# A change to a kernel

A Trainium2 kernel in Tile for eight cores. Each change is traced through the code before it is run; then its result is given, and at the end why.

## The inputs

From the reference program:

~~~python
kernel_name = 'mk_flamingo_gated_d2_seqx_r4_d8367a'
~~~

The reference program's inputs, by name, type and shape, before any split over the cores:

~~~text
x: bfloat16 [16, 128, 512]
ctx_2048: bfloat16 [16, 128, 512]
g_xattn: bfloat16 [2]
g_ffn: bfloat16 [2]
L0_xattn_Wq: bfloat16 [512, 128]
L0_xattn_Wkv: bfloat16 [1024, 128]
L0_xattn_Wout: bfloat16 [128, 512]
L0_xattn_bout: bfloat16 [128]
L0_ffn_gate_w: bfloat16 [8, 512]
L0_ffn_w1: bfloat16 [8, 512, 2048]
L0_ffn_b1: bfloat16 [8, 2048]
L0_ffn_w2: bfloat16 [8, 2048, 512]
L0_ffn_b2: bfloat16 [8, 512]
L1_ffn_gamma: bfloat16 [512]
L1_ffn_beta: bfloat16 [512]
L1_ffn_mu: bfloat16 [512, 16, 128]
L1_ffn_scale: bfloat16 [1]
L1_ffn_W1: bfloat16 [16, 512, 128]
L1_ffn_b1: bfloat16 [16, 128]
L1_ffn_W2: bfloat16 [16, 128, 512]
L1_ffn_b2: bfloat16 [16, 512]
~~~

## The kernel

This version passes the check below. Parts that the changes do not touch are left out, as marked.

~~~python
import math
import numpy as np
import concourse.bass as bass
import concourse.tile as tile
from concourse import mybir
from concourse.libnrt import PhysicalAddress, logical_to_physical_core_id
from concourse.kernels.custom_comms.operand import get_peer_info
from concourse.masks import make_identity
F32 = mybir.dt.float32
BF = mybir.dt.bfloat16
U32 = mybir.dt.uint32
AF = mybir.ActivationFunctionType
OP = mybir.AluOpType
AX = mybir.AxisListType
GROUPS = [list(range(8))]
SH = ("core_a", "core_b", "hbm")
def input_shard_spec():
    return {"x": (SH, None, None), "ctx_2048": (SH, None, None)}
def kernel(tc, ins, outs):
    nc = tc.nc
    out = outs[0]
    PE, DVE, ACT, POOL = nc.tensor, nc.vector, nc.scalar, nc.gpsimd
    order = mybir.DependencyInfo(mybir.DependencyClass.NoSync, mybir.DependencyReason.DATA)
    phase = {"load": None, "insts": []}
    def after(later, earlier):
        tc.add_manual_dep(later.ins, earlier.ins.name, order, reason="table order")
    def act(*args, **kw):
        i = ACT.activation(*args, **kw)
        if phase["load"] is not None:
            after(i, phase["load"])
        phase["insts"].append(i)
        return i
    def table(name):
        i = ACT.preload_act_table_set(name)
        for e in phase["insts"]:
            after(i, e)
        if phase["load"] is not None:
            after(i, phase["load"])
        phase["load"], phase["insts"] = i, []
# ... lines 40 to 47 left out
    ):
        def big():
            return ps.tile([128, 2, 512], F32, name="big")
        def accum():
            return pa.tile([128, 512], F32, name="accum")
        def accumT():
            return pa.tile([128, 1024], BF, name="accumT", tag="accum")
        def small():
            return po.tile([128, 512], F32, name="small")
        def smallT():
            return po.tile([128, 1024], BF, name="smallT", tag="small")
        xb = [per.tile([128, 512], BF, name="xb%d" % b) for b in range(2)]
        ctx = [per.tile([128, 512], BF, name="ctx%d" % b) for b in range(2)]
        ap_cm = tc.sbuf_pool(name="ap", bufs=1)
        ap = ap_cm.__enter__()
        wq_n = ap.tile([128, 4, 128], BF, name="wq_n")
        wkv_n = ap.tile([128, 8, 128], BF, name="wkv_n")
        nc.sync.dma_start(out=xb[0][:], in_=ins["x"][0])
        gg = per.tile([128, 4], BF, name="gg")
# ... lines 67 to 71 left out
        ident = per.tile([128, 128], BF, name="ident")
        make_identity(nc, ident[:])
        ln2_20 = 20.0 * math.log(2.0)
        cst = per.tile([128, 4], F32, name="cst")
# ... lines 76 to 79 left out
        tg = per.tile([128, 4], F32, name="tg")
        act(tg[:], gg[:], AF.Tanh)
        table("natural_log_exp_and_others")
        ones32 = per.tile([128, 128], F32, name="ones32")
        DVE.memset(ones32[:], 1.0)
        onesr = per.tile([128, 128], BF, name="onesr")
        DVE.memset(onesr[:], 1.0)
        vA = ap.tile([128, 2, 4, 8, 65], BF, name="vA")
        DVE.memset(vA[:, :, :, :, 64:65], 1.0)
        vC = per.tile([128, 2, 4, 8, 17], BF, name="vC")
# ... lines 90 to 92 left out
        wo_n = ap.tile([128, 512], BF, name="wo_n")
        nc.sync.dma_start(out=wo_n[:], in_=ins["L0_xattn_Wout"][:, :])
        bout = per.tile([128, 1], BF, name="bout")
        nc.sync.dma_start(out=bout[:], in_=ins["L0_xattn_bout"].rearrange("(p o) -> p o", o=1))
        gate_n = ap.tile([8, 512], BF, name="gate_n")
        nc.sync.dma_start(out=gate_n[:], in_=ins["L0_ffn_gate_w"][:, :])
        b1_n = ap.tile([128, 128], BF, name="b1_n")
# ... lines 100 to 105 left out
        hmask = per.tile([128, 2], F32, name="hmask")
        nc.sync.dma_start(out=hmask[:], in_=nc.inline_tensor(hm, "hmaskn")[:])
        bones32 = ap.tile([128, 128], F32, name="bones32")
        nc.sync.dma_start(out=bones32[:], in_=nc.inline_tensor(bo, "bonesn")[:])
        scb = per.tile([128, 1], BF, name="scb")
        nc.sync.dma_start(out=scb[:], in_=ins["L1_ffn_scale"][:].partition_broadcast(128))
        mu = per.tile([128, 4, 2048], BF, name="mu")
# ... lines 113 to 115 left out
        gam = per.tile([128, 512], BF, name="gam")
        nc.sync.dma_start(out=gam[:], in_=ins["L1_ffn_gamma"][:].partition_broadcast(128))
        bet = per.tile([128, 512], BF, name="bet")
        nc.sync.dma_start(out=bet[:], in_=ins["L1_ffn_beta"][:].partition_broadcast(128))
        b1bc = per.tile([128, 2048], BF, name="b1bc")
        nc.sync.dma_start(out=b1bc[:], in_=ins["L1_ffn_b1"].rearrange("e h -> (e h)").partition_broadcast(128))
        b2e = per.tile([16, 512], BF, name="b2e")
        nc.sync.dma_start(out=b2e[:], in_=ins["L1_ffn_b2"][:, :])
        W1 = per.tile([128, 4, 16, 128], BF, name="W1")
        for k in range(4):
            nc.sync.dma_start(out=W1[:, k], in_=ins["L1_ffn_W1"][:, k * 128:(k + 1) * 128, :].rearrange("e p h -> p e h"))
        def ln_stats(src, eps2=False):
            st = wk.tile([128, 6], F32, name="st")
            DVE.bn_stats(st[:], src)
            mv = wk.tile([128, 2], F32, name="mv")
            DVE.bn_aggr(mv[:], st[:])
            ve = wk.tile([128, 1], F32, name="ve")
            if eps2:
                DVE.tensor_scalar(ve[:], mv[:, 1:2], 1.0 + 1e-5, 1e-10, OP.mult, OP.add)
            else:
                DVE.tensor_scalar(ve[:], mv[:, 1:2], 1e-5, None, OP.add)
            return mv, ve
        def ln_rstd(ve):
            rs = wk.tile([128, 1], F32, name="rs")
            act(rs[:], ve[:], AF.Ln)
            act(rs[:], rs[:], AF.Exp, scale=-0.5)
            return rs
        def ln_apply(dst, src, mv, rs):
            DVE.tensor_scalar(dst, src, mv[:, 0:1], rs[:], OP.subtract, OP.mult)
        def copy(eng, dst, src):
            if eng is ACT:
                act(dst, src, AF.Copy)
            else:
                eng.tensor_copy(dst, src)
        xln = [ap.tile([128, 512], BF, name="xln%d" % b) for b in range(2)]
        mv0, ve0 = ln_stats(xb[0][:])
        WqT = ap.tile([128, 512], BF, name="WqT")
        WkvT = ap.tile([128, 1024], BF, name="WkvT")
# ... lines 154 to 171 left out
        qA = [[ap.tile([128, 512], BF, name="qA%d%d" % (b, h)) for h in range(4)] for b in range(2)]
        kA = [[ap.tile([128, 512], BF, name="kA%d%d" % (b, h)) for h in range(4)] for b in range(2)]
        def proj_k(b, hp, eng=DVE):
            p = small()
            PE.matmul(p[:], lhsT=WkvT[:, hp * 128:(hp + 1) * 128], rhs=ctx[b][:], start=True, stop=True)
            copy(eng, kA[b][hp][:], p[:])
        def proj_q(b, hp, eng=DVE):
            p = small()
            PE.matmul(p[:], lhsT=WqT[:, hp * 128:(hp + 1) * 128], rhs=xln[b][:], start=True, stop=True)
            copy(eng, qA[b][hp][:], p[:])
        def proj_v(b, jc, eng=DVE):
            p = small()
            PE.matmul(p[:], lhsT=ctx[b][:, jc * 128:(jc + 1) * 128], rhs=WkvT[:, 512:1024], start=True, stop=True)
            copy(eng, vA[:, b, jc, :, 0:64], p[:].rearrange("p (h d) -> p h d", h=8))
# ... lines 186 to 188 left out
        X = [per.tile([128, 512], F32, name="X%d" % b) for b in range(2)]
        x1T = per.tile([128, 4, 256], BF, name="x1T")
        lg = per.tile([128, 2, 8], F32, name="lg")
        v0 = per.tile([128, 4], F32, name="v0")
        gateT = per.tile([128, 4, 8], BF, name="gateT")
        gate32 = per.tile([128, 4, 8], F32, name="gate32")
        b1T = per.tile([128, 8, 16], F32, name="b1T")
        WoT = ap.tile([128, 4, 128], BF, name="WoT")
        gb = per.tile([128, 1], F32, name="gb")
        scf = per.tile([128, 1], F32, name="scf")
        bones = per.tile([128, 128], BF, name="bones")
        RA = per.tile([128, 2, 8, 4], F32, name="RA")
        RC = per.tile([128, 2, 4, 4, 2], F32, name="RC")
        RD = per.tile([128, 2, 17], F32, name="RD")
        xl1 = [per.tile([128, 512], BF, name="xl1%d" % b) for b in range(2)]
        kTE = per.tile([128, 2, 2, 512], BF, name="kTE")
        muss = per.tile([128, 16], F32, name="muss")
        def misc0():
            t = smallT()
            for i in range(4):
                PE.transpose(t[:, i * 128:(i + 1) * 128], wo_n[:, i * 128:(i + 1) * 128], ident[:])
            DVE.tensor_copy(WoT[:].rearrange("p a b -> p (a b)"), t[:, 0:512])
        def misc1():
            DVE.tensor_scalar(gb[:], bout[:], tg[:, 0:1], None, OP.mult)
            for b in range(2):
                POOL.tensor_scalar(X[b][:], xb[b][:], gb[:], None, OP.add)
            POOL.tensor_copy(bones[:], bones32[:])
            POOL.tensor_copy(scf[:], scb[:])
        def misc2():
            t = smallT()
            for i in range(4):
                PE.transpose(t[:, i * 8:(i + 1) * 8], gate_n[:, i * 128:(i + 1) * 128], ident[0:8, 0:8])
            DVE.tensor_copy(gateT[:].rearrange("p a b -> p (a b)"), t[:, 0:32])
            POOL.tensor_copy(gate32[:], gateT[:])
        def misc3():
            tb = smallT()
            PE.transpose(tb[:, 0:128], b1_n[:], ident[:])
            DVE.tensor_copy(b1T[:].rearrange("p a b -> p (a b)"), tb[:, 0:128])
        pc = {}
        def prepC0(b):
            t = smallT()
            for jc in range(4):
                PE.transpose(t[:, jc * 128:(jc + 1) * 128], ctx[b][:, jc * 128:(jc + 1) * 128], ident[:])
            DVE.tensor_copy(vC[:, b, :, :, 0:16], t[:, 0:512].rearrange("p (j h d) -> p j h d", j=4, h=8))
            sq = wk.tile([128, 32, 16], F32, name="sqc", tag="f32t")
            sv = sq[:].rearrange("p (j h) d -> p j h d", j=4)
            POOL.tensor_tensor(sv, vC[:, b, :, :, 0:16], vC[:, b, :, :, 0:16], OP.mult)
            pc[b] = sq
        def prepC0b(b):
            ss = wk.tile([128, 32], F32, name="ssc")
            DVE.tensor_reduce(ss[:], pc[b][:], axis=AX.X, op=OP.add)
            DVE.tensor_scalar(ss[:], ss[:], 1e-24, None, OP.max)
            pc[b] = ss
        def prepC1(b):
            ss = pc[b]
            act(ss[:], ss[:], AF.Ln, scale=float(2.0 ** 40))
            act(ss[:], ss[:], AF.Exp, scale=-0.5, bias=cst[:, 0:1])
            kT = wk.tile([128, 4, 8, 16], BF, name="kT")
            POOL.tensor_tensor(kT[:], vC[:, b, :, :, 0:16], ss[:].rearrange("p (j h) -> p j h", j=4).unsqueeze(3).to_broadcast([128, 4, 8, 16]), OP.mult)
            pc[b] = kT
        def prepC2(b):
            t2 = smallT()
            kTf = pc[b][:].rearrange("p j h d -> p (j h d)")
            for jc in range(4):
                PE.transpose(t2[:, jc * 128:(jc + 1) * 128], kTf[:, jc * 128:(jc + 1) * 128], ident[:])
            for par in range(2):
                DVE.tensor_scalar(kTE[:, b, par, :], t2[:, 0:512], hmask[:, par:par + 1], None, OP.mult)
        musq = {}
        def mu_sq(k):
            m = wk.tile([128, 2048], BF, name="musq")
            musq[k] = m
            for q in range(4):
                sl = slice(q * 512, (q + 1) * 512)
                POOL.tensor_tensor(m[:, sl], mu[:, k, sl], mu[:, k, sl], OP.mult)
        def mu_ss(k):
            pk = small()
            for e in range(16):
                PE.matmul(pk[:, e:e + 1], lhsT=musq[k][:, e * 128:(e + 1) * 128], rhs=onesr[:, 0:1], start=True, stop=True)
            if k == 0:
                DVE.tensor_copy(muss[:], pk[:, 0:16])
            else:
                DVE.tensor_tensor(muss[:], muss[:], pk[:, 0:16], OP.add)
        atA = [ap.tile([128, 4, 128], BF, name="atA%d" % i) for i in range(2)]
        aTs = [[ap.tile([128, 512], BF, name="aTs%d%d" % (b, h)) for h in range(4)] for b in range(2)]
        units = [(b, hp) for b in range(2) for hp in range(4)]
        pts = {}
        def S_A(u, jc):
            b, hp = units[u]
            if jc == 0:
                pts[u] = pp.tile([128, 4, 2, 512], BF, name="pT")
            s = big()
            for h in range(2):
                PE.matmul(s[:, h, :], lhsT=kA[b][hp][h * 64:(h + 1) * 64, jc * 128:(jc + 1) * 128], rhs=qA[b][hp][h * 64:(h + 1) * 64, :], start=True, stop=True)
            act(pts[u][:, jc], s[:], AF.Exp)
        oo = {}
        def AV_A(u, h):
            b, hp = units[u]
            oo[u, h] = accum()
            ov = oo[u, h][:, 0:260].rearrange("p (i d) -> p i d", i=4)
            for it in range(4):
                for jc in range(4):
                    PE.matmul(ov[:, it, :], lhsT=pts[u][:, jc, h, it * 128:(it + 1) * 128], rhs=vA[:, b, jc, 2 * hp + h, :], start=(jc == 0), stop=(jc == 3))
            r = RA[:, b, 2 * hp + h, :].unsqueeze(2)
            DVE.reciprocal(r, ov[:, :, 64:65])
            DVE.tensor_tensor(atA[u % 2][:, :, h * 64:(h + 1) * 64], ov[:, :, 0:64], r.to_broadcast([128, 4, 64]), OP.mult)
        def N_A(u):
            b, hp = units[u]
            t = smallT()
            for it in range(4):
                PE.transpose(t[:, it * 128:(it + 1) * 128], atA[u % 2][:, it, :], ident[:])
            DVE.tensor_copy(aTs[b][hp][:], t[:, 0:512])
        st = {}
        def O_A(b, h0, h1):
            if h0 == 0:
                oo["acc", b] = small()
            acc = oo["acc", b]
            for hp in range(h0, h1):
                PE.matmul(acc[:], lhsT=WoT[:, hp, :], rhs=aTs[b][hp][:], start=(hp == 0), stop=(hp == 3))
            if h1 == 4:
                DVE.scalar_tensor_tensor(X[b][:], acc[:], tg[:, 0:1], X[b][:], OP.mult, OP.add)
                st[b] = ln_stats(X[b][:])
        def L_A0(b):
            st["rs", b] = ln_rstd(st[b][1])
        def L_A1(b):
            ln_apply(xl1[b][:], X[b][:], st[b][0], st["rs", b])
        def V_A(b):
            p = small()
            for k in range(4):
                PE.matmul(p[:, k:k + 1], lhsT=xl1[b][:, k * 128:(k + 1) * 128], rhs=onesr[:, 0:1], start=True, stop=True)
            if b == 0:
                DVE.tensor_copy(v0[:], p[:, 0:4])
            else:
                DVE.tensor_tensor(v0[:], v0[:], p[:, 0:4], OP.add)
        def T_A(b):
            t = smallT()
            for k in range(4):
                PE.transpose(t[:, k * 128:(k + 1) * 128], xl1[b][:, k * 128:(k + 1) * 128], ident[:])
            DVE.tensor_copy(x1T[:, :, b * 128:(b + 1) * 128], t[:, 0:512].rearrange("p (k n) -> p k n", k=4))
        def G_A(b):
            l = small()
            for k in range(4):
                PE.matmul(l[:, 0:8], lhsT=x1T[:, k, b * 128:(b + 1) * 128], rhs=gateT[:, k, :], start=(k == 0), stop=(k == 3))
            DVE.tensor_copy(lg[:, b, :], l[:, 0:8])
# ... lines 332 to 385 left out
        mine = per.tile([1, 8], F32, name="mine")
        DVE.tensor_copy(mine[:], sl[0:1, 0:8])
        every = per.tile([1, 8, 8], F32, name="every")
# ... lines 389 to 401 left out
        tot = per.tile([1, 8], F32, name="tot")
        DVE.tensor_reduce(tot[:], every[:].rearrange("p r e -> p e r"), axis=AX.X, op=OP.add)
        mx = per.tile([1, 8], F32, name="mx")
        DVE.max(mx[:], tot[:])
        idx = per.tile([1, 8], U32, name="idx")
        DVE.max_index(idx[:], mx[:], tot[:])
        for b in range(2):
            prepC0b(b)
            prepC1(b)
        table("gelu_apprx_tanh_and_others")
        ap_cm.__exit__(None, None, None)
        tail = []
        with tc.sbuf_pool(name="ew", bufs=1, reuse_waits="tile") as ew:
            w1s = ew.tile([128, 2, 4, 2048], BF, name="w1s")
            w2s = ew.tile([128, 2, 16, 512], BF, name="w2s")
            b2s = ew.tile([128, 2, 512], BF, name="b2s")
            b1s = ew.tile([128, 2, 16], F32, name="b1s")
            lsel = ew.tile([128, 2, 2], F32, name="lsel")
            evs = [nc.sync.value_load(idx[0:1, k:k + 1], min_val=0, max_val=7) for k in range(2)]
            for k in range(2):
                w1v = ins["L0_ffn_w1"][bass.ds(evs[k], 1), :, :].rearrange("o (k p) f -> p (o k) f", p=128)
                for fq in range(4):
                    nc.sync.dma_start(out=w1s[:, k, :, fq * 512:(fq + 1) * 512], in_=w1v[:, :, fq * 512:(fq + 1) * 512])
            for k in range(2):
                w2v = ins["L0_ffn_w2"][bass.ds(evs[k], 1), :, :].rearrange("o (c p) d -> p (o c) d", p=128)
                for fq in range(2):
                    nc.sync.dma_start(out=w2s[:, k, fq * 8:(fq + 1) * 8, :], in_=w2v[:, fq * 8:(fq + 1) * 8, :])
            for k in range(2):
                nc.sync.dma_start(out=b2s[:, k:k + 1, :], in_=ins["L0_ffn_b2"][bass.ds(evs[k], 1), :].partition_broadcast(128))
            for k in range(2):
                vv = DVE.value_load(idx[0:1, k:k + 1], min_val=0, max_val=7)
                DVE.tensor_copy(b1s[:, k:k + 1, :], b1T[:, bass.ds(vv, 1), :])
                DVE.tensor_copy(lsel[:, :, k:k + 1], lg[:, :, bass.ds(vv, 1)])
            dif = ew.tile([128, 2, 1], F32, name="dif")
            DVE.tensor_tensor(dif[:], lsel[:, :, 1:2], lsel[:, :, 0:1], OP.subtract)
            th = ew.tile([128, 2, 1], F32, name="th")
            act(th[:], dif[:], AF.Tanh, scale=0.5)
            rw = ew.tile([128, 2, 2], F32, name="rw")
            DVE.tensor_scalar(rw[:, :, 1:2], th[:], 0.5, 0.5, OP.mult, OP.add)
# ... lines 441 to 444 left out
            hT = ew.tile([128, 2, 16, 256], BF, name="hT")
            def H_B(k, c4):
                p = big()
                pv = p[:].rearrange("p a (c n) -> p (a c) n", c=2)
                for c in range(4):
                    f = c4 * 4 + c
                    for d in range(4):
                        PE.matmul(pv[:, c, :], lhsT=w1s[:, k, d, f * 128:(f + 1) * 128], rhs=x1T[:, d, :], start=(d == 0), stop=(d == 3))
                for c in range(4):
                    f = c4 * 4 + c
                    act(hT[:, k, f, :], pv[:, c, :], AF.Gelu_apprx_tanh, bias=b1s[:, k, f:f + 1])
            yt = {}
            def Y_B(k, b, f0, f1):
                if f0 == 0:
                    yt[k, b] = accum()
                y = yt[k, b]
                for f in range(f0, f1):
                    PE.matmul(y[:], lhsT=hT[:, k, f, b * 128:(b + 1) * 128], rhs=w2s[:, k, f, :], start=(f == 0), stop=(f == 15))
                if f1 == 16:
                    DVE.scalar_tensor_tensor(X[b][:], y[:], rw[:, b, k:k + 1], X[b][:], OP.mult, OP.add)
            for k in range(2):
                for c4 in range(4):
                    H_B(k, c4)
            for b in range(2):
                prepC2(b)
            mu_ss(2)
            mu_ss(3)
            DVE.tensor_scalar(muss[:], muss[:], 1e-24, None, OP.max)
            rmu = per.tile([128, 16], F32, name="rmu")
            for b in range(2):
                for k in range(2):
                    DVE.scalar_tensor_tensor(X[b][:], b2s[:, k, :], rw[:, b, k:k + 1], X[b][:], OP.mult, OP.add)
            table("natural_log_exp_and_others")
            act(rmu[:], muss[:], AF.Ln, scale=float(2.0 ** 40))
            act(rmu[:], rmu[:], AF.Exp, scale=-0.5, bias=cst[:, 0:1])
            DVE.tensor_scalar(rmu[:], rmu[:], scf[:], None, OP.mult)
            Y_B(0, 0, 0, 16)
            Y_B(1, 0, 0, 16)
            qn = [per.tile([128, 512], BF, name="qn%d" % b) for b in range(2)]
            atC = [per.tile([128, 4, 4, 2, 16], BF, name="atC%d" % b) for b in range(2)]
            qc = {}
            def Q_C0(b):
                qc[b, "st"] = ln_stats(X[b][:])
            def Q_C1(b):
                qc[b, "rs"] = ln_rstd(qc[b, "st"][1])
                if b == 0:
                    Q_C1b(b)
            def Q_C1b(b):
                xl = wk.tile([128, 512], BF, name="xl")
                ln_apply(xl[:], X[b][:], qc[b, "st"][0], qc[b, "rs"])
                sq = wk.tile([128, 512], BF, name="sq")
                DVE.tensor_tensor(sq[:], xl[:], xl[:], OP.mult)
                qc[b] = xl, sq
            def Q_C2(b):
                xl, sq = qc[b]
                ss = small()
                PE.matmul(ss[:], lhsT=bones[:], rhs=sq[:], start=True, stop=True)
                sc = wk.tile([128, 512], F32, name="scq", tag="f32t")
                DVE.tensor_scalar(sc[:], ss[:], 1e-24, None, OP.max)
                qc[b] = xl, sc
            def Q_C3(b):
                xl, sc = qc[b]
                act(sc[:], sc[:], AF.Ln, scale=float(2.0 ** 40))
                rq = wk.tile([128, 512], F32, name="rq", tag="f32t")
                act(rq[:], sc[:], AF.Exp, scale=-0.5, bias=cst[:, 2:3])
                qc[b] = xl, rq
                if b == 0:
                    Q_C3b(b)
            def Q_C3b(b):
                xl, rq = qc[b]
                DVE.tensor_tensor(qn[b][:], xl[:], rq[:], OP.mult)
# ... lines 516 to 522 left out
            def S_C(b, v, jc):
                par, g2 = v // 2, v % 2
                if jc == 0:
                    pts[b, v] = pp.tile([128, 4, 2, 512], BF, name="pT")
                s = big()
                for u in range(2):
                    g = g2 * 2 + u
                    PE.matmul(s[:, u, :], lhsT=kTE[g * 32:(g + 1) * 32, b, par, jc * 128:(jc + 1) * 128], rhs=qn[b][g * 32:(g + 1) * 32, :], start=True, stop=True, tile_position=(g * 32, 0))
                act(pts[b, v][:, jc], s[:], AF.Exp)
            def AV_C(b, v, u):
                par, g2 = v // 2, v % 2
                if u == 0:
                    oo[b, v] = accum()
                ov = oo[b, v][:, 0:136].rearrange("p (i h d) -> p i h d", i=4, h=2)
                h = 2 * (g2 * 2 + u) + par
                for it in range(4):
                    for jc in range(4):
                        PE.matmul(ov[:, it, u, :], lhsT=pts[b, v][:, jc, u, it * 128:(it + 1) * 128], rhs=vC[:, b, jc, h, :], start=(jc == 0), stop=(jc == 3))
                if u == 1:
                    r = RC[:, b, v, :, :].unsqueeze(3)
                    DVE.reciprocal(r, ov[:, :, :, 16:17])
                    DVE.tensor_tensor(atC[b][:, :, g2 * 2:g2 * 2 + 2, par, :], ov[:, :, :, 0:16], r.to_broadcast([128, 4, 2, 16]), OP.mult)
            def O_C(b):
                t = smallT()
                af = atC[b][:].rearrange("p i g q d -> p i (g q d)")
                for it in range(4):
                    PE.transpose(t[:, it * 128:(it + 1) * 128], af[:, it, :], ident[:])
                DVE.scalar_tensor_tensor(X[b][:], t[:, 0:512], tg[:, 1:2], X[b][:], OP.mult, OP.add)
            cu = [(b, v) for b in range(2) for v in range(4)]
            def C_unit(i, f0=(), f1=()):
                for h, fl in ((0, f0), (1, f1)):
                    if i < 8:
                        S_C(*cu[i], 2 * h)
                        S_C(*cu[i], 2 * h + 1)
                    if i > 0:
                        AV_C(*cu[i - 1], h)
                    for f in fl:
                        f()
            C_unit(0, [lambda: Y_B(1, 1, 5, 9)], [lambda: Y_B(1, 1, 9, 13)])
            C_unit(1, [lambda: Y_B(1, 1, 13, 15)], [lambda: Y_B(1, 1, 15, 16), lambda: Q_C0(1)])
        with tc.sbuf_pool(name="dp", bufs=1, reuse_waits="tile") as dp:
            W2 = dp.tile([128, 16, 512], BF, name="W2")
            for q in range(2):
                nc.sync.dma_start(out=W2[:, q * 8:(q + 1) * 8], in_=ins["L1_ffn_W2"][q * 8:(q + 1) * 8].rearrange("e h d -> h e d"))
            ev = [dp.tile([128, 8, 512], BF, name="ev%d" % b) for b in range(2)]
            for b in range(2):
                POOL.memset(ev[b][:], 0.0)
            C_unit(2, [lambda: Q_C1(1)], [lambda: Q_C1b(1)])
            C_unit(3, [lambda: Q_C2(1), lambda: Q_C3(1)], [lambda: Q_C3b(1)])
            def make_D(b):
                S = {}
                def d0a():
                    S["st"] = ln_stats(X[b][:], eps2=True)
                def d0b():
                    S["rs"] = ln_rstd(S["st"][1])
                def d0c():
                    mv, rs = S["st"][0], S["rs"]
                    z = wk.tile([128, 512], F32, name="z", tag="f32t")
                    DVE.scalar_tensor_tensor(z[:], X[b][:], mv[:, 0:1], gam[:], OP.subtract, OP.mult)
                    DVE.scalar_tensor_tensor(z[:], z[:], rs[:], bet[:], OP.mult, OP.add)
                    zj = wk.tile([128, 512], BF, name="zj")
                    ssz = wk.tile([128, 1], F32, name="ssz")
                    DVE.scalar_tensor_tensor(zj[:], z[:], 1.0, z[:], OP.mult, OP.mult, accum_out=ssz[:])
                    DVE.tensor_scalar(ssz[:], ssz[:], 1e-24, None, OP.max)
                    S["z"], S["ssz"] = z, ssz
                def d0d():
                    ssz = S["ssz"]
                    act(ssz[:], ssz[:], AF.Ln, scale=float(2.0 ** 40))
                    rz = wk.tile([128, 1], F32, name="rz")
                    act(rz[:], ssz[:], AF.Exp, scale=-0.5, bias=cst[:, 0:1])
                    nz = wk.tile([128, 1], F32, name="nz")
                    act(nz[:], ssz[:], AF.Exp, scale=0.5, bias=cst[:, 1:2])
                    S["nz"], S["rz"] = nz, rz
                def d0e():
                    xn = wk.tile([128, 512], BF, name="xn")
                    DVE.tensor_scalar(xn[:], S["z"][:], S["rz"][:], None, OP.mult)
                    S["xn"] = xn
                def d1():
                    xnT = wk.tile([128, 4, 128], BF, name="xnT")
                    t = smallT()
                    for k in range(4):
                        PE.transpose(t[:, k * 128:(k + 1) * 128], S["xn"][:, k * 128:(k + 1) * 128], ident[:])
                    DVE.tensor_copy(xnT[:].rearrange("p a b -> p (a b)"), t[:, 0:512])
                    S["xnT"] = xnT
                    for n in ("ET", "E", "Zb", "H", "UT"):
                        S[n] = dp.tile([128, 16, 128], BF, name="%s%d" % (n, b))
                    S["cs"] = dp.tile([128, 16], F32, name="cs%d" % b)
                def d2(g):
                    p = small() if b == 0 else big()[:, 0]
                    pv = p[:].rearrange("p (c n) -> p c n", c=4) if b == 0 else p.rearrange("p (c n) -> p c n", c=4)
                    for e in range(4):
                        ee = g * 4 + e
                        for k in range(4):
                            PE.matmul(pv[:, e, :], lhsT=mu[:, k, ee * 128:(ee + 1) * 128], rhs=S["xnT"][:, k, :], start=(k == 0), stop=(k == 3))
                    for e in range(4):
                        act(S["ET"][:, g * 4 + e, :], pv[:, e, :], AF.Exp, scale=rmu[:, g * 4 + e:g * 4 + e + 1])
                def d2b(g):
                    eg = slice(g * 4, (g + 1) * 4)
                    DVE.tensor_reduce(S["cs"][:, eg], S["ET"][:, eg, :], axis=AX.X, op=OP.add)
                    DVE.reciprocal(RD[:, b, eg], S["cs"][:, eg])
                def d3(g):
                    eg = slice(g * 4, (g + 1) * 4)
                    t = accumT()
                    for e in range(4):
                        PE.transpose(t[:, e * 128:(e + 1) * 128], S["ET"][:, g * 4 + e, :], ident[:])
                    copy(DVE, S["E"][:, eg, :].rearrange("p a b -> p (a b)"), t[:, 0:512])
                def d4(g):
                    p = small()
                    for k in range(4):
                        PE.matmul(p[:], lhsT=S["xnT"][:, k, :], rhs=W1[:, k, g * 4:(g + 1) * 4, :].rearrange("p e h -> p (e h)"), start=(k == 0), stop=(k == 3))
                    DVE.scalar_tensor_tensor(S["Zb"][:, g * 4:(g + 1) * 4, :].rearrange("p a b -> p (a b)"), p[:], S["nz"][:], b1bc[:, g * 512:(g + 1) * 512], OP.mult, OP.add)
                def d5(g):
                    eg = slice(g * 4, (g + 1) * 4)
                    p = accum()
                    pv = p[:].rearrange("p (c n) -> p c n", c=4)
                    for e in range(4):
                        PE.matmul(pv[:, e, :], lhsT=S["E"][:, g * 4 + e, :], rhs=S["Zb"][:, g * 4 + e, :], start=True, stop=True)
                    G = wk.tile([128, 4, 128], BF, name="G", bufs=5)
                    DVE.tensor_tensor(G[:], pv, RD[:, b, eg].unsqueeze(2).to_broadcast([128, 4, 128]), OP.mult)
                    S["G", g] = G
                def d6(g):
                    act(S["H"][:, g * 4:(g + 1) * 4, :], S["G", g][:], AF.Gelu)
                def d7(g):
                    eg = slice(g * 4, (g + 1) * 4)
                    p = small()
                    pv = p[:].rearrange("p (c n) -> p c n", c=4)
                    for e in range(4):
                        PE.matmul(pv[:, e, :], lhsT=S["H"][:, g * 4 + e, :], rhs=S["ET"][:, g * 4 + e, :], start=True, stop=True)
                    copy(DVE if g % 2 else ACT, S["UT"][:, eg, :].rearrange("p a b -> p (a b)"), p[:])
                def d8():
                    pt = small()
                    for e in range(16):
                        PE.matmul(pt[:, e:e + 1], lhsT=S["ET"][:, e, :], rhs=onesr[:, 0:1], start=True, stop=True)
                    Tn = wk.tile([128, 16], BF, name="Tn")
                    DVE.tensor_copy(Tn[:], pt[:, 0:16])
                    rsum = wk.tile([128, 1], F32, name="rsum")
                    DVE.tensor_reduce(rsum[:], pt[:, 0:16], axis=AX.X, op=OP.add)
                    DVE.reciprocal(RD[:, b, 16:17], rsum[:])
                    rr = wk.tile([128, 1], F32, name="rrD")
                    DVE.tensor_scalar(rr[:], RD[:, b, 16:17], tg[:, 3:4], None, OP.mult)
                    S["Tn"], S["rr"] = Tn, rr
                    S["ob"] = wk.tile([128, 512], BF, name="ob")
                def d8b():
                    t = smallT()
                    PE.transpose(t[0:16, 0:128], S["Tn"][:], ident[:])
                    Tt = wk.tile([16, 128], BF, name="Tt")
                    DVE.tensor_copy(Tt[:], t[0:16, 0:128])
                    S["Tt"] = Tt
                def d9(c0, c1):
                    p = accum()
                    PE.matmul(p[:, 0:c1 - c0], lhsT=S["Tt"][:], rhs=b2e[:, c0:c1], start=True, stop=False)
                    for e in range(16):
                        PE.matmul(p[:, 0:c1 - c0], lhsT=S["UT"][:, e, :], rhs=W2[:, e, c0:c1], start=False, stop=(e == 15))
                    DVE.scalar_tensor_tensor(S["ob"][:, c0:c1], p[:, 0:c1 - c0], S["rr"][:], X[b][:, c0:c1], OP.mult, OP.add)
                    send(b, S["ob"], c0, c1)
                return (d0a, d0b, d0c, d0d, d0e, d2b, d8b), d1, d2, d3, d4, d5, d6, d7, d8, d9
            outv = out.rearrange("(r b) c n -> b c r n", b=2)
            coll_cm = tc.collective(replica_groups=GROUPS, shared_outs=[ev[0][:], ev[1][:]], sems=3, alternate_barrier_sems=True)
            coll = coll_cm.__enter__()
            slots = list(coll.sems)
            def send(b, ob, c0, c1):
                recv = slots.pop(0)
                for arm in tc.SwitchCoreId([mybir.EngineType.Pool], n=128):
                    base = arm.logical - arm.logical % 8
                    peers = [PhysicalAddress.from_phys(logical_to_physical_core_id(base + r, arm.node_id_4), node_id=arm.node_id_4) for r in range(8)]
                    masks = [get_peer_info(q, peers[0]).peer_dma_mask for q in peers]
                    me = arm.logical % 8
                    coll.remote_dma(
                        ev[b][:, me, c0:c1], ob[:, c0:c1], remote_sem=recv,
                        pid=peers[0].pnc, routing_id=peers[0].rid, dma_engine_mask=masks[me],
                    )
                    if me == 0:
                        coll.wait_inc(recv, sum(bin(m).count("1") for m in masks), acquire=[ev[b][:, :, c0:c1]])
                nc.sync.dma_start(out=outv[b][:, :, c0:c1], in_=ev[b][:, :, c0:c1])
            D0 = make_D(0)
            D1 = make_D(1)
            C_unit(4)
            C_unit(5, [lambda: O_C(0), D0[0][0], D0[0][1]], [D0[0][2], D0[0][3]])
            C_unit(6, [D0[0][4], D0[1], lambda: D0[2](0)], [lambda: D0[2](1)])
            C_unit(7, [lambda: D0[2](2), lambda: D0[0][5](0), lambda: D0[3](0)], [lambda: D0[2](3), lambda: D0[0][5](1), lambda: D0[3](1)])
            C_unit(8, [lambda: D0[4](0), lambda: D0[0][5](2), lambda: D0[3](2)], [lambda: D0[4](1), lambda: D0[0][5](3), lambda: D0[3](3)])
            O_C(1)
            D1[0][0]()
            D1[0][1]()
            D0[4](2)
            D0[5](0)
            D1[0][2]()
            D1[0][3]()
            D0[4](3)
            D0[5](1)
            D0[8]()
            D1[0][4]()
            D0[5](2)
            D0[5](3)
            D1[1]()
            for g in range(4):
                D1[2](g)
            table("gelu_and_others")
            for g in range(4):
                D0[6](g)
            D0[0][6]()
            for g in range(4):
                D1[0][5](g)
                D1[3](g)
                D1[4](g)
            for g in range(4):
                D0[7](g)
            for g in range(4):
                D1[5](g)
            D1[8]()
            D0[9](0, 512)
            D1[0][6]()
            for g in range(4):
                D1[6](g)
                D1[7](g)
            D1[9](0, 256)
            D1[9](256, 512)
            coll_cm.__exit__(None, None, None)
~~~

## The check

Each version is built for the chip and then run in the instruction-level simulator with its race detector on. The run must end, and the outputs must be finite and agree with the reference within bounds. A version can fail by a data race, a semaphore race, a deadlock, NaN or inf, wrong values, a read of memory that it has not written, or a refusal by the build. The simulator fills memory that was never written with NaN and refuses most reads of bytes that still belong to an earlier tile. Tile gives a tile its slot at its first write; tiles of one tag take their slots in the order in which the code first writes them, while other ready work may be reordered; a deadlock over slots is found when the kernel is built. The race detector takes semaphore waits and drains, with what follows from them, as order. Queue order serves between TensorE's matmuls and transposes, except in the row-tile case below; on another engine it does not order a compute instruction's write after an earlier compute instruction's read, whatever the distance. It also counts as data races, when nothing orders them, two engines on one PSUM bank and 32-partition quadrant, reads included; two matmuls from different row tiles of one tiling mode into one bank and quadrant; and two Pool instructions in which different Q7 cores both read or both write the same 16 partitions, the cores being counted from each operand's start partition. A wait on an engine's compute instruction covers its earlier compute instructions. Most reads of SBUF or PSUM bytes last written under another tensor's name are refused, padding included.

## Change 1, to the kernel above

~~~diff
--- before.py
+++ after.py
@@ -207,11 +207,9 @@
             t = smallT()
             for i in range(4):
                 PE.transpose(t[:, i * 128:(i + 1) * 128], wo_n[:, i * 128:(i + 1) * 128], ident[:])
-            DVE.tensor_copy(WoT[:].rearrange("p a b -> p (a b)"), t[:, 0:512])
+            DVE.tensor_scalar(WoT[:].rearrange("p a b -> p (a b)"), t[:, 0:512], tg[:, 0:1], None, OP.mult)
         def misc1():
             DVE.tensor_scalar(gb[:], bout[:], tg[:, 0:1], None, OP.mult)
-            for b in range(2):
-                POOL.tensor_scalar(X[b][:], xb[b][:], gb[:], None, OP.add)
             POOL.tensor_copy(bones[:], bones32[:])
             POOL.tensor_copy(scf[:], scb[:])
         def misc2():
@@ -260,14 +258,16 @@
             for q in range(4):
                 sl = slice(q * 512, (q + 1) * 512)
                 POOL.tensor_tensor(m[:, sl], mu[:, k, sl], mu[:, k, sl], OP.mult)
+        mups = {}
         def mu_ss(k):
-            pk = small()
+            pk = mups[k] = small()
             for e in range(16):
                 PE.matmul(pk[:, e:e + 1], lhsT=musq[k][:, e * 128:(e + 1) * 128], rhs=onesr[:, 0:1], start=True, stop=True)
+        def mu_acc(k):
             if k == 0:
-                DVE.tensor_copy(muss[:], pk[:, 0:16])
+                DVE.tensor_copy(muss[:], mups[k][:, 0:16])
             else:
-                DVE.tensor_tensor(muss[:], muss[:], pk[:, 0:16], OP.add)
+                DVE.tensor_tensor(muss[:], muss[:], mups[k][:, 0:16], OP.add)
         atA = [ap.tile([128, 4, 128], BF, name="atA%d" % i) for i in range(2)]
         aTs = [[ap.tile([128, 512], BF, name="aTs%d%d" % (b, h)) for h in range(4)] for b in range(2)]
         units = [(b, hp) for b in range(2) for hp in range(4)]
@@ -301,16 +301,22 @@
         def O_A(b, h0, h1):
             if h0 == 0:
                 oo["acc", b] = small()
+                PE.matmul(oo["acc", b][:], lhsT=ident[:], rhs=xb[b][:], start=True, stop=False)
             acc = oo["acc", b]
             for hp in range(h0, h1):
-                PE.matmul(acc[:], lhsT=WoT[:, hp, :], rhs=aTs[b][hp][:], start=(hp == 0), stop=(hp == 3))
+                PE.matmul(acc[:], lhsT=WoT[:, hp, :], rhs=aTs[b][hp][:], start=False, stop=(hp == 3))
             if h1 == 4:
-                DVE.scalar_tensor_tensor(X[b][:], acc[:], tg[:, 0:1], X[b][:], OP.mult, OP.add)
-                st[b] = ln_stats(X[b][:])
+                if b == 0:
+                    DVE.tensor_scalar(X[b][:], acc[:], gb[:], None, OP.add)
+                    st[b] = ln_stats(X[b][:])
+                else:
+                    st[b] = ln_stats(acc[:])
         def L_A0(b):
             st["rs", b] = ln_rstd(st[b][1])
+            if b == 1:
+                act(X[b][:], oo["acc", b][:], AF.Identity, bias=gb[:])
         def L_A1(b):
-            ln_apply(xl1[b][:], X[b][:], st[b][0], st["rs", b])
+            ln_apply(xl1[b][:], X[b][:] if b == 0 else oo["acc", b][:], st[b][0], st["rs", b])
         def V_A(b):
             p = small()
             for k in range(4):
@@ -405,6 +411,14 @@
         DVE.max(mx[:], tot[:])
         idx = per.tile([1, 8], U32, name="idx")
         DVE.max_index(idx[:], mx[:], tot[:])
+        warm = per.tile([128, 512], BF, name="warm")
+        POOL.memset(warm[:], 0.5)
+        DVE.tensor_copy(warm[0:1, 0:8], tot[:])
+        mu_acc(0)
+        mu_acc(1)
+        wp = small()
+        for i in range(6):
+            PE.matmul(wp[:], lhsT=ident[:], rhs=warm[:], start=True, stop=True)
         for b in range(2):
             prepC0b(b)
             prepC1(b)
@@ -417,11 +431,13 @@
             b2s = ew.tile([128, 2, 512], BF, name="b2s")
             b1s = ew.tile([128, 2, 16], F32, name="b1s")
             lsel = ew.tile([128, 2, 2], F32, name="lsel")
-            evs = [nc.sync.value_load(idx[0:1, k:k + 1], min_val=0, max_val=7) for k in range(2)]
+            evs = []
             for k in range(2):
+                evs.append(nc.sync.value_load(idx[0:1, k:k + 1], min_val=0, max_val=7))
                 w1v = ins["L0_ffn_w1"][bass.ds(evs[k], 1), :, :].rearrange("o (k p) f -> p (o k) f", p=128)
-                for fq in range(4):
-                    nc.sync.dma_start(out=w1s[:, k, :, fq * 512:(fq + 1) * 512], in_=w1v[:, :, fq * 512:(fq + 1) * 512])
+                cuts = [0, 256, 512, 1024, 1536, 2048] if k == 0 else [0, 512, 1024, 1536, 2048]
+                for c0, c1 in zip(cuts, cuts[1:]):
+                    nc.sync.dma_start(out=w1s[:, k, :, c0:c1], in_=w1v[:, :, c0:c1])
             for k in range(2):
                 w2v = ins["L0_ffn_w2"][bass.ds(evs[k], 1), :, :].rearrange("o (c p) d -> p (o c) d", p=128)
                 for fq in range(2):
@@ -469,6 +485,8 @@
                 prepC2(b)
             mu_ss(2)
             mu_ss(3)
+            mu_acc(2)
+            mu_acc(3)
             DVE.tensor_scalar(muss[:], muss[:], 1e-24, None, OP.max)
             rmu = per.tile([128, 16], F32, name="rmu")
             for b in range(2):
@@ -549,10 +567,12 @@
                     PE.transpose(t[:, it * 128:(it + 1) * 128], af[:, it, :], ident[:])
                 DVE.scalar_tensor_tensor(X[b][:], t[:, 0:512], tg[:, 1:2], X[b][:], OP.mult, OP.add)
             cu = [(b, v) for b in range(2) for v in range(4)]
-            def C_unit(i, f0=(), f1=()):
-                for h, fl in ((0, f0), (1, f1)):
+            def C_unit(i, f0=(), f1=(), m0=(), m1=()):
+                for h, fl, md in ((0, f0, m0), (1, f1, m1)):
                     if i < 8:
                         S_C(*cu[i], 2 * h)
+                        for f in md:
+                            f()
                         S_C(*cu[i], 2 * h + 1)
                     if i > 0:
                         AV_C(*cu[i - 1], h)
@@ -568,7 +588,7 @@
             for b in range(2):
                 POOL.memset(ev[b][:], 0.0)
             C_unit(2, [lambda: Q_C1(1)], [lambda: Q_C1b(1)])
-            C_unit(3, [lambda: Q_C2(1), lambda: Q_C3(1)], [lambda: Q_C3b(1)])
+            C_unit(3, [lambda: Q_C2(1)], [lambda: Q_C3b(1)], [], [lambda: Q_C3(1)])
             def make_D(b):
                 S = {}
                 def d0a():
@@ -599,7 +619,7 @@
                     S["xn"] = xn
                 def d1():
                     xnT = wk.tile([128, 4, 128], BF, name="xnT")
-                    t = smallT()
+                    t = accumT()
                     for k in range(4):
                         PE.transpose(t[:, k * 128:(k + 1) * 128], S["xn"][:, k * 128:(k + 1) * 128], ident[:])
                     DVE.tensor_copy(xnT[:].rearrange("p a b -> p (a b)"), t[:, 0:512])
@@ -608,17 +628,22 @@
                         S[n] = dp.tile([128, 16, 128], BF, name="%s%d" % (n, b))
                     S["cs"] = dp.tile([128, 16], F32, name="cs%d" % b)
                 def d2(g):
-                    p = small() if b == 0 else big()[:, 0]
-                    pv = p[:].rearrange("p (c n) -> p c n", c=4) if b == 0 else p.rearrange("p (c n) -> p c n", c=4)
+                    p = small()
+                    pv = p[:].rearrange("p (c n) -> p c n", c=4)
                     for e in range(4):
                         ee = g * 4 + e
                         for k in range(4):
                             PE.matmul(pv[:, e, :], lhsT=mu[:, k, ee * 128:(ee + 1) * 128], rhs=S["xnT"][:, k, :], start=(k == 0), stop=(k == 3))
                     for e in range(4):
-                        act(S["ET"][:, g * 4 + e, :], pv[:, e, :], AF.Exp, scale=rmu[:, g * 4 + e:g * 4 + e + 1])
+                        ee = g * 4 + e
+                        if b == 0:
+                            act(S["ET"][:, ee, :], pv[:, e, :], AF.Exp, scale=rmu[:, ee:ee + 1])
+                        else:
+                            act(S["ET"][:, ee, :], pv[:, e, :], AF.Exp, scale=rmu[:, ee:ee + 1], accum_out=S["cs"][:, ee:ee + 1])
                 def d2b(g):
                     eg = slice(g * 4, (g + 1) * 4)
-                    DVE.tensor_reduce(S["cs"][:, eg], S["ET"][:, eg, :], axis=AX.X, op=OP.add)
+                    if b == 0:
+                        DVE.tensor_reduce(S["cs"][:, eg], S["ET"][:, eg, :], axis=AX.X, op=OP.add)
                     DVE.reciprocal(RD[:, b, eg], S["cs"][:, eg])
                 def d3(g):
                     eg = slice(g * 4, (g + 1) * 4)
@@ -626,29 +651,32 @@
                     for e in range(4):
                         PE.transpose(t[:, e * 128:(e + 1) * 128], S["ET"][:, g * 4 + e, :], ident[:])
                     copy(DVE, S["E"][:, eg, :].rearrange("p a b -> p (a b)"), t[:, 0:512])
-                def d4(g):
-                    p = small()
+                def d4p(g):
+                    p = S["zp", g] = small()
                     for k in range(4):
                         PE.matmul(p[:], lhsT=S["xnT"][:, k, :], rhs=W1[:, k, g * 4:(g + 1) * 4, :].rearrange("p e h -> p (e h)"), start=(k == 0), stop=(k == 3))
-                    DVE.scalar_tensor_tensor(S["Zb"][:, g * 4:(g + 1) * 4, :].rearrange("p a b -> p (a b)"), p[:], S["nz"][:], b1bc[:, g * 512:(g + 1) * 512], OP.mult, OP.add)
+                def d4v(g):
+                    DVE.scalar_tensor_tensor(S["Zb"][:, g * 4:(g + 1) * 4, :].rearrange("p a b -> p (a b)"), S["zp", g][:], S["nz"][:], b1bc[:, g * 512:(g + 1) * 512], OP.mult, OP.add)
+                def d4(g):
+                    d4p(g)
+                    d4v(g)
                 def d5(g):
-                    eg = slice(g * 4, (g + 1) * 4)
-                    p = accum()
-                    pv = p[:].rearrange("p (c n) -> p c n", c=4)
+                    if g % 2 == 0:
+                        S["hp"] = big()
+                    S["hp", g] = S["hp"][:, g % 2, :].rearrange("p (c n) -> p c n", c=4)
                     for e in range(4):
-                        PE.matmul(pv[:, e, :], lhsT=S["E"][:, g * 4 + e, :], rhs=S["Zb"][:, g * 4 + e, :], start=True, stop=True)
-                    G = wk.tile([128, 4, 128], BF, name="G", bufs=5)
-                    DVE.tensor_tensor(G[:], pv, RD[:, b, eg].unsqueeze(2).to_broadcast([128, 4, 128]), OP.mult)
-                    S["G", g] = G
+                        PE.matmul(S["hp", g][:, e, :], lhsT=S["E"][:, g * 4 + e, :], rhs=S["Zb"][:, g * 4 + e, :], start=True, stop=True)
                 def d6(g):
-                    act(S["H"][:, g * 4:(g + 1) * 4, :], S["G", g][:], AF.Gelu)
+                    for e in range(4):
+                        ee = g * 4 + e
+                        act(S["H"][:, ee, :], S["hp", g][:, e, :], AF.Gelu, scale=RD[:, b, ee:ee + 1])
                 def d7(g):
                     eg = slice(g * 4, (g + 1) * 4)
-                    p = small()
+                    p = accum() if b == 0 else small()
                     pv = p[:].rearrange("p (c n) -> p c n", c=4)
                     for e in range(4):
                         PE.matmul(pv[:, e, :], lhsT=S["H"][:, g * 4 + e, :], rhs=S["ET"][:, g * 4 + e, :], start=True, stop=True)
-                    copy(DVE if g % 2 else ACT, S["UT"][:, eg, :].rearrange("p a b -> p (a b)"), p[:])
+                    copy(DVE if b == 0 or g % 2 else ACT, S["UT"][:, eg, :].rearrange("p a b -> p (a b)"), p[:])
                 def d8():
                     pt = small()
                     for e in range(16):
@@ -675,7 +703,7 @@
                         PE.matmul(p[:, 0:c1 - c0], lhsT=S["UT"][:, e, :], rhs=W2[:, e, c0:c1], start=False, stop=(e == 15))
                     DVE.scalar_tensor_tensor(S["ob"][:, c0:c1], p[:, 0:c1 - c0], S["rr"][:], X[b][:, c0:c1], OP.mult, OP.add)
                     send(b, S["ob"], c0, c1)
-                return (d0a, d0b, d0c, d0d, d0e, d2b, d8b), d1, d2, d3, d4, d5, d6, d7, d8, d9
+                return (d0a, d0b, d0c, d0d, d0e, d2b, d8b, d4p, d4v), d1, d2, d3, d4, d5, d6, d7, d8, d9
             outv = out.rearrange("(r b) c n -> b c r n", b=2)
             coll_cm = tc.collective(replica_groups=GROUPS, shared_outs=[ev[0][:], ev[1][:]], sems=3, alternate_barrier_sems=True)
             coll = coll_cm.__enter__()
@@ -696,45 +724,72 @@
                 nc.sync.dma_start(out=outv[b][:, :, c0:c1], in_=ev[b][:, :, c0:c1])
             D0 = make_D(0)
             D1 = make_D(1)
+            (a0, a1, a2, a3, a4, rc0, tt0, zp0, zv0), ax0, lo0, et0, zb0, hp0, ge0, ut0, tr0, ou0 = D0
+            (c0, c1, c2, c3, c4, rc1, tt1, zp1, zv1), ax1, lo1, et1, zb1, hp1, ge1, ut1, tr1, ou1 = D1
             C_unit(4)
-            C_unit(5, [lambda: O_C(0), D0[0][0], D0[0][1]], [D0[0][2], D0[0][3]])
-            C_unit(6, [D0[0][4], D0[1], lambda: D0[2](0)], [lambda: D0[2](1)])
-            C_unit(7, [lambda: D0[2](2), lambda: D0[0][5](0), lambda: D0[3](0)], [lambda: D0[2](3), lambda: D0[0][5](1), lambda: D0[3](1)])
-            C_unit(8, [lambda: D0[4](0), lambda: D0[0][5](2), lambda: D0[3](2)], [lambda: D0[4](1), lambda: D0[0][5](3), lambda: D0[3](3)])
+            C_unit(5, [lambda: O_C(0), a0], [a2], [], [a1])
+            C_unit(6, [a3], [a4, ax0, lambda: lo0(0)])
+            C_unit(7, [lambda: rc0(0), lambda: et0(0), lambda: lo0(1)], [lambda: rc0(1), lambda: et0(1), lambda: lo0(2)])
+            C_unit(8, [lambda: lo0(3), lambda: zp0(0)], [lambda: rc0(2), lambda: et0(2)])
             O_C(1)
-            D1[0][0]()
-            D1[0][1]()
-            D0[4](2)
-            D0[5](0)
-            D1[0][2]()
-            D1[0][3]()
-            D0[4](3)
-            D0[5](1)
-            D0[8]()
-            D1[0][4]()
-            D0[5](2)
-            D0[5](3)
-            D1[1]()
-            for g in range(4):
-                D1[2](g)
+            c0()
+            c1()
+            zp0(1)
+            zv0(0)
+            rc0(3)
+            et0(3)
+            c2()
+            c3()
+            zp0(2)
+            zv0(1)
+            zp0(3)
+            c4()
+            ax1()
+            zv0(2)
+            zv0(3)
+            lo1(0)
+            hp0(0)
+            hp0(1)
+            lo1(1)
+            hp0(2)
+            hp0(3)
+            lo1(2)
+            lo1(3)
+            tr0()
             table("gelu_and_others")
             for g in range(4):
-                D0[6](g)
-            D0[0][6]()
+                ge0(g)
+            zp1(0)
+            rc1(0)
+            et1(0)
+            zv1(0)
+            rc1(1)
+            et1(1)
+            zp1(1)
+            zv1(1)
+            tt0()
             for g in range(4):
-                D1[0][5](g)
-                D1[3](g)
-                D1[4](g)
-            for g in range(4):
-                D0[7](g)
-            for g in range(4):
-                D1[5](g)
-            D1[8]()
-            D0[9](0, 512)
-            D1[0][6]()
-            for g in range(4):
-                D1[6](g)
-                D1[7](g)
-            D1[9](0, 256)
-            D1[9](256, 512)
+                ut0(g)
+                if g < 2:
+                    rc1(g + 2)
+                    et1(g + 2)
+                    zp1(g + 2)
+                    zv1(g + 2)
+            hp1(0)
+            hp1(1)
+            ge1(0)
+            ge1(1)
+            hp1(2)
+            hp1(3)
+            tr1()
+            ou0(0, 512)
+            tt1()
+            ut1(0)
+            ge1(2)
+            ge1(3)
+            ut1(1)
+            ut1(2)
+            ut1(3)
+            ou1(0, 256)
+            ou1(256, 512)
             coll_cm.__exit__(None, None, None)
~~~

### Trace

1. Hunks in order.
 - misc0 scales WoT by `tg[:, 0:1]`; misc1 drops the two Pool writes of X.
 - mu_ss keeps its `small` tile in `mups`; the new mu_acc does the DVE part.
 - O_A opens with an identity matmul of xb. For b = 1, stats and normalisation read PSUM and ACT writes X[1].
 - New `warm` tile (1 KiB per partition), mu_acc(0) and (1), and six matmuls into `wp`.
 - w1s pieces are recut; mu_acc(2) and (3) are added.
 - C_unit gains m0/m1, and Q_C3(1) moves there.
 - d1 moves to accumT, d2 to small for both b, with accum_out for b = 1.
 - d4 is split; d5 goes to big, d6 reads PSUM with a scale, d7 uses accum for b = 0.
 - The return tuple grows and the tail is reordered.

2. Is X still written before it is read, and is the value the same? Formerly X = xb + gb, then X = acc·tg + X. Now `lhsT=ident[:], rhs=xb[b][:], start=True` puts xb in acc, and four matmuls with start=False add the scaled attention. Only the first clears has_written, as the Trainium skill's PSUM page asks of a group. For b = 0, `DVE.tensor_scalar(X[b][:], acc[:], gb[:], ...)` writes all of X[0]. For b = 1, `act(X[b][:], ..., AF.Identity, bias=gb[:])` writes all of X[1]. The printed readers of X, such as the b2s sum, Y_B and Q_C0, come after.

3. Stats for b = 1 omit gb: a wrong value? gb is [128,1], constant along the 512 normalised columns. The mean moves with it, the variance does not, and ln_apply subtracts the mean of the same acc. Thus xl1[1] is unchanged, and X[1] receives gb itself. Scaling WoT puts tg on the contraction partitions; this equals the old factor if tg is uniform over partitions. Its load is in left-out lines, but the old code applied tg[:, 0:1] to channel partitions as one gate. Rounding WoT once more in bf16 is small.

4. Does acc for b = 1 meet a bank conflict? bn_stats and ln_apply on DVE and Identity on ACT read one bank. The PSUM page counts two engines reading one bank as a collision; these are accesses to one tile under Tile, which serialises same-bank pairs of two engines. No ordering is removed by hand.

5. mu_ss(0) and mu_ss(1): are their `small` tiles held too long? They now live until `mu_acc(0)`, `mu_acc(1)` after max_index. The calls lie in left-out lines, as does the size of po. Were po two slots and a later `small` first-written before mu_acc, a cycle could arise: by its data mu_acc follows only muss and the two PSUM tiles, and slot order in code would matter only if mu_acc depended on that later tile. Nothing printed makes its data depend on a later small tile, though whether DVE may run it ahead of max_index rests on the reordering of ready work. The printed part shows no cycle; this stays the main unknown. k = 0 writes muss before k = 1 adds, so muss starts initialised.

6. Is `warm` fully written? `POOL.memset(warm[:], 0.5)` covers 128×512, then DVE overwrites [0:1, 0:8] with finite tot. ident and warm are bf16; wp is one 512-column fp32 bank, never read. No NaN source here.

7. w1s cuts for k = 0 are 0, 256, 512, 1024, 1536, 2048; for k = 1 they are 0, 512, 1024, 1536, 2048. Both cover 2048. `evs[k]` is appended before use.

8. C_unit(3): h = 0 runs S_C(…,0), S_C(…,1), AV_C, Q_C2(1); h = 1 runs S_C(…,2), Q_C3(1), S_C(…,3), AV_C, Q_C3b(1). qn[1] is thus written before C_unit(4) reads it. C_unit(5): O_C(0), a0, then a1, then a2, which is data order. C_unit(6): a3, then a4, ax0, lo0(0).

9. Tuple unpacking: the first element has nine entries, (d0a … d8b, d4p, d4v), against nine names; nine more functions d1 … d9 match ax, lo, et, zb, hp, ge, ut, tr, ou. Do `c0`, `c1` clobber closures? d9 and send take them as parameters, and the w1s loop has finished. No clash.

10. Small slots in the tail, taking two as the tightest plausible case: zp0(0) holds one, O_C(1) takes and frees the other, zp0(1) takes it. zv0(0) frees one before zp0(2), zv0(1) frees one before zp0(3), and zv0(2), zv0(3) free both before lo1(0) and lo1(1). lo1 tiles end at their Exp. tr0 ends with DVE reads. At most two are live.

11. Big slots: hp0(0), hp0(1) share one tile, hp0(2), hp0(3) the next, held until ge0 after the Gelu table. Does anything the table waits for need big? lo1 was moved to small, so no. hp1(0) follows ge0(0), ge0(1); hp1(2) follows ge0(2), ge0(3). With one slot, hp0(2) would wait for ge0, whose table waits only for lo1, still no dependence cycle.

12. Accum: during C_unit(7) AV_C holds one while et0(0) takes another, as many as before. ax0 comes after AV_C(…,1); ax1 after et0(3). ut0(g) alternates with et1(g+2), each freed by a DVE copy.

13. d5/d6: `scale=RD[:, b, ee:ee + 1]` needs rc first. rc0(3) precedes hp0 and rc1(0..3) all precede ge1. Four start=True matmuls in one bank clear bits, not data, on disjoint columns, and nothing accumulates later. gelu(scale·h) equals the former gelu of the product, without the bf16 step. For b = 1, sixteen accum_out columns of cs are each written in lo1 before rc1; cs is F32, and the activation page lists PSUM input, pointer scale and accumulator output as legal.

14. UT and outputs: H1 for g = 0 is ready at ge1(0) before ut1(0); ge1(2), ge1(3) precede ut1(2). tt0 follows tr0 and precedes ou0; tt1 follows tr1 and precedes ou1. Three sends pop three slots with sems=3, as before. Identity runs before the gelu table; the table chain still orders the Exps before it and the Gelus after.

15. Space: warm adds 1 KiB, while G with bufs=5 (1 KiB each) disappears. Net use falls.

16. Weighing: no printed fault is found. The riskiest new accesses are the long-held mups tiles, closed as far as visible by mu_acc's dependence on nothing but them, and acc of b = 1 read by two engines, closed by Tile's bank tracking. The remaining risk is a slot deadlock in left-out lines. The forecast is a pass.

Verdict before the run: it passes the check (chance of passing: 77 in 100).

### Result

The version passed the check.

## Why change 1 passed

A near version deadlocked:

~~~text
concourse.bass_interp.DeadlockException: Deadlock detected!
Tile smallT_2098 (needed by I-2099, InstMatmult from kernel.py::624) is waiting for a slot of tag 'small' of pool 'po' (bufs=2); all of that tag's slots are held by small_2084, small_2090.
If the tiles on a line above must be live at the same time, raise bufs= for their tag or give some of them another tag.
Core 0, ins I-2100, InstMatmult from kernel.py::624 deadlocked waiting for instruction I-2099, InstMatmult from kernel.py::624 to start in instruction I-2100
Core 0, ins I-2101, InstMatmult from kernel.py::624 deadlocked waiting for instruction I-2099, InstMatmult from kernel.py::624 to start in instruction I-2101
[cut]
~~~

From that version to this one:

~~~diff
--- before.py
+++ after.py
@@ -620,5 +620,5 @@
                 def d1():
                     xnT = wk.tile([128, 4, 128], BF, name="xnT")
-                    t = smallT()
+                    t = accumT()
                     for k in range(4):
                         PE.transpose(t[:, k * 128:(k + 1) * 128], S["xn"][:, k * 128:(k + 1) * 128], ident[:])
~~~

The tightest place is `po`, tag `small`, around `ax1()`. The tail runs `zp0(2)`, `zv0(1)`, `zp0(3)`, `c4()`, `ax1()`, `zv0(2)`, `zv0(3)`. The split of d4 lets a `small` tile stay held between `zp0` and its `zv0`, so at `ax1()` the tiles of `zp0(2)` and `zp0(3)` are both live. The line that keeps this right is `t = accumT()` in `d1`: the transposes take a slot of tag `accum`, whose last printed user before them, `et0(3)`, has already been copied out.

The near version had `t = smallT()` there. Its message gives `po` as `bufs=2`, with smallT_2098 waiting while small_2084 and small_2090 hold both slots. The holders are likely `zp0(2)` and `zp0(3)`. The numbering fits: four matmuls and `zv0(1)` lie between 2084 and 2090, then four matmuls, xn, its write and xnT before 2098.

The message shows the case: a third tile of a two-slot tag, written before the code's releasing reads, deadlocks at build when those reads come to wait behind it, as here, although `zv0(2)` reads nothing that `d1` makes. How the releasing reads come to wait is not in the printed part of the message.

In the kernel before the change, `d4` did its matmuls and the DVE read in one call, so `D1[1]()` found no z tile held.

On a chip. No chip run of this version is shown, and a pass in the simulator leaves that open.

The trace in hindsight. Steps 10 and 12 decided it: at most two `small` tiles live, and `ax1` on `accum` after `et0(3)`. Step 10's assumed two slots is confirmed by the message. The trace never asked what `d1` would meet on `small`.

Step 5 is false in "slot order in code would matter only if mu_acc depended on that later tile": the near version deadlocked though `zv0(2)` depends on no such tile. Step 11's "no dependence cycle" for a single big slot rests on the same idea and was not run. Its "whose table waits only for lo1" is also false: `table` orders itself after every act of the phase. Among these are the Exps of `S_C`, which read big tiles, so the "so no" of step 11 is false as well; those tiles are only written earlier in the code. Step 16 closes the risk of the `mups` tiles by what `mu_acc` depends on, which is the false reason of step 5 again.

The pass settles step 5's doubt about long-held tiles in left-out lines. The slot counts of `accum` and big stayed unprinted.

To carry over. When a matmul and the read that frees its PSUM tile are split into separate calls, count the live tiles of that tag at each call placed between them. Where the engines keep the written order, count in code order, even if the freeing read does not depend on the tile that waits.
